# A change to a kernel

A Trainium2 kernel in raw Bass. Each change is traced through the code before it is run; then its result is given, and at the end why.

## The inputs

From the reference program:

~~~python
kernel_name = 'mk_flamingo_gated_d1_seqx_r8_07eef5'
~~~

The reference program's inputs, by name, type and shape:

~~~text
x: float32 [4, 256, 256]
ctx_512: float32 [4, 1601, 64]
g_xattn: float32 [1]
g_ffn: float32 [1]
L0_xattn_Wq: float32 [2048, 256]
L0_xattn_w_kc_q: float32 [16, 128, 192]
L0_xattn_w_kc_kv: float32 [16, 128, 64]
L0_xattn_W_qr: float32 [16, 192, 64]
L0_xattn_W_kr: float32 [16, 64, 64]
L0_xattn_Wo: float32 [256, 2048]
L0_ffn_w1: float32 [1024, 256]
L0_ffn_g1: float32 [256]
L0_ffn_w2: float32 [1024, 256]
L0_ffn_g2: float32 [256]
L0_ffn_w3: float32 [256, 1024]
L0_ffn_g3: float32 [1024]
~~~

## The kernel

This version passes the check below. Parts that the changes do not touch are left out, as marked.

~~~python
from contextlib import ExitStack
import numpy as np
import concourse.bass as bass
from concourse import mybir
F32 = mybir.dt.float32
F32R = mybir.dt.float32r
BF16 = mybir.dt.bfloat16
ALU = mybir.AluOpType
ACT = mybir.ActivationFunctionType
AX = mybir.AxisListType
P = 128
BATCH, SEQ, DIM = 4, 256, 256
TOK = BATCH * SEQ
NT = TOK // P
L, DC = 1601, 64
HEADS, HK, DCQ, R = 16, 128, 192, 64
HP = HEADS // 2
FF = 1024
# ... lines 19 to 24 left out
MAXW = [402, 400, 400, 400]
MAXO = [0, 402, 802, 1202]
KB = 96
# ... lines 28 to 35 stand in the diff
def chunks_of(k):
    return [c for c in (2 * k, 2 * k + 1) if c < NC]
def flamingo_block(nc, x, ctx_in, cos_in, sin_in, wq, kcqT, wqr, wkrT, kckv, woT, w1, w2, w3,
                   g1, g2, g3, gx, gf, ident_in, out):
    with ExitStack() as stack:
        def sb(name, shape, dt=F32):
            return stack.enter_context(nc.sbuf_tensor(name, shape, dt))
        def sem(name):
            return stack.enter_context(nc.semaphore(name))
        ps = stack.enter_context(nc.psum_tensor("ps", [P, 8, 512], F32))
        kA = sb("kA", [P, BATCH, LE], F32R)
        kB = sb("kB", [KB, BATCH, LE], F32R)
# ... lines 48 to 52 left out
        A_now = sb("A_now", [P, 2, 2, P])
# ... lines 54 to 56 left out
        ctxT = sb("ctxT", [P, HP, TOK])
# ... lines 58 to 62 left out
        identb = sb("identb", [P, P], BF16)
        ones = sb("ones", [P, P])
        x_sb = sb("x_sb", [P, NT, DIM])
        stats = sb("stats", [P, NT, 6])
        mv = sb("mv", [P, NT, 2])
        rs = sb("rs", [P, 8, NT])
        gates = sb("gates", [P, 2])
        wq_sb = ctxT[:, 0:4, :].rearrange("p a t -> p (a t)").rearrange("p (h c) -> p h c", h=HEADS)
        kcqT_sb = ctxT[0:96, 4:8, :].rearrange("p a t -> p (a t)").rearrange("p (q h k) -> p q h k", q=2, h=HEADS)
        flat = prob[:, :, :].rearrange("p a t -> p (a t)")
        wqr_sb = flat[0:96, 0:2048].rearrange("p (q h r) -> p q h r", q=2, h=HEADS)
        wkrT_sb = flat[0:64, 2048:3072].rearrange("p (h d) -> p h d", h=HEADS)
# ... lines 75 to 81 stand in the diff
        khl = scratch[0:CH, 2560:2560 + 2 * 1664].rearrange("p (s c e d) -> p s c e d", s=2, c=NC, e=2)
        xn = prob[:, 3, :].rearrange("p (t d) -> p t d", d=DIM)
# ... lines 84 to 105 stand in the diff
        hg = ctxT
        one = sb("one", [P, 96])
        psb = ps[:, :, :].bitcast(BF16)
# ... lines 109 to 115 left out
        late_in = sem("late_in")
        fold_out_in = sem("fold_out_in")
        gates_in = sem("gates_in")
        gains_in = sem("gains_in")
# ... lines 120 to 125 left out
        gate_tanh = sem("gate_tanh")
# ... lines 127 to 129 left out
        dve_chain = sem("dve_chain")
        act_chain = sem("act_chain")
        pool_chain = sem("pool_chain")
        var_ready = sem("var_ready")
# ... lines 134 to 153 left out
        norm_done = sem("norm_done")
        b_filled = sem("b_filled")
        b_drained = sem("b_drained")
        y_filled = sem("y_filled")
        y_done = sem("y_done")
        s_part = sem("s_part")
        s_all = sem("s_all")
        s_copied = sem("s_copied")
        tern_ready = sem("tern_ready")
        scale_ready = sem("scale_ready")
        q12_ready = sem("q12_ready")
        qT_filled = sem("qT_filled")
        qT_ready = sem("qT_ready")
        up_filled = sem("up_filled")
        silu_done = sem("silu_done")
# ... lines 169 to 189 left out
        def _(sp):
            sp.dma_start(x_sb[:], x.rearrange("(t p) d -> p t d", p=P)).then_inc(x_in, 16)
            sp.dma_start(ident[:], ident_in).then_inc(ident_loaded, 16)
            sp.dma_start(cos_sb, cos_in).then_inc(tables_in, 16)
            sp.dma_start(sin_sb, sin_in).then_inc(tables_in, 16)
            sp.wait_ge(kv_cleared, 1)
            def load_ctx(b):
                sp.dma_start(kv[:, b, 0:NC - 1, :],
                             ctx_in[b, 0:CH * (NC - 1), :].rearrange("(c p) d -> p c d", p=CH)).then_inc(ctx_loaded[b], 16)
                sp.dma_start(kv[0:LAST, b, NC - 1, :], ctx_in[b, CH * (NC - 1):L, :]).then_inc(ctx_loaded[b], 16)
            load_ctx(0)
            sp.dma_start(kcqT_sb, kcqT).then_inc(fold_in, 16)
            sp.dma_start(wqr_sb, wqr).then_inc(fold_in, 16)
            sp.dma_start(wkrT_sb, wkrT).then_inc(fold_in, 16)
            load_ctx(1)
            sp.dma_start(wq_sb, wq).then_inc(wq_in, 16)
            load_ctx(2)
            load_ctx(3)
            sp.dma_start(gates[:, 0:1], gx.partition_broadcast(P)).then_inc(gates_in, 16)
            sp.dma_start(gates[:, 1:2], gf.partition_broadcast(P)).then_inc(gates_in, 16)
            sp.wait_ge(setup_filled, last_fold1 + 1)
            sp.dma_start(woT_sb, woT).then_inc(fold_out_in, 16)
# ... lines 212 to 220 stand in the diff
            sp.dma_start(g3_b, g3.partition_broadcast(P)).then_inc(gains_in, 16)
            for t in range(NT):
                sp.wait_ge(y_out, t + 1)
                sp.dma_start(out[t * P:(t + 1) * P, :], o_sb[:, t % 2, :]).then_inc(stored[t % 2], 16)
            for i in range(2):
                sp.wait_ge(stored[i], 16 * NT // 2)
        def project_queries(pe, hp, b, item, staged):
            if staged is not None:
                pe.wait_ge(a_staged, staged)
            if not isinstance(item, int) or item > 1:
                pe.wait_ge(ring_drained, item - 1)
            for h in range(2):
                for c in range(2):
                    last = nc.tensor.matmul(ps[:, 4, h * SEQ:(h + 1) * SEQ], A_now[:, c, h, :],
                                            xnT[:, c, b * SEQ:(b + 1) * SEQ], start=(h == 0 and c == 0),
                                            stop=(c == 1), skip_group_check=True)
            last.then_inc(ring_filled, 1)
        def max_scores(pe, b, n, item):
            t, w = divmod(n, 4)
            j = 1 + n
            if not isinstance(item, int) or item > 1:
                pe.wait_ge(ring_drained, item - 1)
            nc.tensor.matmul(ps[:, 4 + j % 2, 0:MAXW[w]], qA[:, b % 2, t * P:(t + 1) * P],
                             kA[:, b, MAXO[w]:MAXO[w] + MAXW[w]], start=True, stop=True).then_inc(ring_filled, 1)
        def bias_rows(pe, unit, item):
            pe.wait_ge(m_split, unit + 1)
            pe.wait_ge(ring_drained, item - 1)
            for t in range(4):
                last = nc.tensor.matmul(ps[64:67, 5, t * P:(t + 1) * P], mparts[:, t, 0:3], identb[:],
                                        start=(t == 0), stop=True, skip_group_check=True)
            last.then_inc(ring_filled, 1)
        def take_queries(dve, b, unit, item, link):
            dve.wait_ge(ring_filled, item + 1)
            link(nc.vector.tensor_copy(qA[:, b % 2, :], ps[:, 4, :]))
            nc.vector.tensor_tensor(qB[0:DC, b % 2, :], ps[0:DC, 4, :], qA[0:DC, b % 2, :].bitcast(F32),
                                    ALU.subtract).then_inc(ring_drained, 1)
        def take_max(dve, n, item):
            t, w = divmod(n, 4)
            dve.wait_ge(ring_filled, item + 1)
            nc.vector.reduce_max(mx16[:, t, w:w + 1], ps[:, 4 + (1 + n) % 2, 0:MAXW[w]], AX.X).then_inc(ring_drained, 1)
        def split_max(dve, drained, link):
            dve.wait_ge(ring_drained, drained)
            link(nc.vector.tensor_reduce(mx[:], mx16[:], AX.X, ALU.max, negate=True))
            link(nc.vector.tensor_copy(mparts[:, :, 0], mx[:]))
            link(nc.vector.tensor_tensor(mrest[:], mx[:], mparts[:, :, 0], ALU.subtract))
            link(nc.vector.tensor_copy(mparts[:, :, 1], mrest[:]))
            nc.vector.tensor_tensor(mparts[:, :, 2], mrest[:], mparts[:, :, 1], ALU.subtract).then_inc(m_split, 1)
# ... lines 268 to 274 stand in the diff
            def __call__(self, ins):
                self.n += 1
                ins.then_inc(self.s, 1)
                self.eng.wait_ge(self.s, self.base + self.n)
        def rotate(eng, engine, b, rot, link):
            eng.wait_ge(ctx_loaded[b], 32)
            half = DC // 2
            k0 = kv[:, b, :, :]
            link(engine.tensor_tensor(rot[:, :, 0:half], k0[:, :, half:DC], sin_sb[:, :, 0:half], ALU.mult))
            link(engine.tensor_tensor(rot[:, :, half:DC], k0[:, :, 0:half], sin_sb[:, :, half:DC], ALU.mult))
            link(engine.tensor_tensor(k0, k0, cos_sb, ALU.mult))
            return engine.tensor_tensor(k0, k0, rot, ALU.add)
# ... lines 287 to 289 left out
        def row_stats(dve, link, src, n):
            for t in range(NT):
                last = nc.vector.bn_stats(stats[:, t, :], src[:, t, :])
            link(last)
            for t in range(NT):
                last = nc.vector.bn_aggr(mv[:, t, :], stats[:, t, :])
            link(last)
            inverse_root(dve, link, mv[:, :, 1], LN_EPS, n)
        def inverse_root(dve, link, v, eps, n):
            nc.vector.tensor_scalar(rs[:, 0, :], v, eps, None, ALU.add).then_inc(var_ready, 1)
            dve.wait_ge(sqrt_ready, n)
            link(nc.vector.reciprocal(rs[:, 2, :], rs[:, 1, :]))
            link(nc.vector.tensor_tensor(rs[:, 3, :], rs[:, 2, :], rs[:, 2, :], ALU.mult))
            link(nc.vector.tensor_tensor(rs[:, 3, :], rs[:, 3, :], rs[:, 0, :], ALU.mult))
# ... lines 304 to 327 stand in the diff
            for t in range(NT):
                if t >= 2:
                    pe.wait_ge(silu_done, t - 1)
                    pe.wait_ge(h_done, t - 1)
                for i in range(2):
# ... lines 333 to 364 stand in the diff
                act.wait_ge(qT_filled, t + 1)
                nc.scalar.activation(qT12[:, :, :, t * P:(t + 1) * P],
                                     psb[:, t, 0:4 * P].rearrange("p (i c k) -> p i c k", i=2, c=2), ACT.Copy).then_inc(qT_ready, 1)
            def square(t):
                act.wait_ge(h_done, t + 1)
                if t:
                    act.wait_ge(sq_done, t)
                nc.scalar.activation(junk, h_sb[:, t % 2, :], ACT.Square, accum_out=one[:, 64 + t:65 + t]).then_inc(sq_done, 1)
            for t in range(NT):
                act.wait_ge(up_filled, t + 1)
                act.wait_ge(scale_ready, 1)
# ... lines 376 to 408 stand in the diff
            link(nc.vector.tensor_scalar(one[:, 24:27], one[:, 24:27], 0.5, None, ALU.mult))
            nc.vector.tensor_tensor(one[:, 32:35], one[:, 8:11], one[:, 12:15], ALU.mult).then_inc(tanh_in, 1)
            dve.wait_ge(tanh_in, 1)
            link(nc.vector.reciprocal(one[:, 32:35], one[:, 32:35]))
            dve.wait_ge(tanh_out, 1)
            link(nc.vector.tensor_tensor(one[:, 28:31], one[:, 4:7], one[:, 28:31], ALU.subtract))
            link(nc.vector.tensor_tensor(one[:, 28:31], one[:, 28:31], one[:, 32:35], ALU.mult))
            link(nc.vector.tensor_tensor(one[:, 32:35], one[:, 24:27], one[:, 28:31], ALU.add))
        def row_scales(link, root, amax, gain, mul, back):
            link(nc.vector.tensor_tensor(back, root, amax, ALU.mult))
            link(nc.vector.tensor_scalar(back, back, 1e-4, 1.0 / 127.0, ALU.max, ALU.mult))
# ... lines 420 to 454 stand in the diff
                dve.wait_ge(silu_done, t + 1)
                if t >= 2:
                    dve.wait_ge(sq_done, t - 1)
                    dve.wait_ge(hg_done, t - 1)
                nc.vector.scalar_tensor_tensor(h_sb[:, t % 2, :],
                                               ps[:, UPB(t, 1, 0):UPB(t, 1, 0) + 2, :].rearrange("p a n -> p (a n)"),
                                               one[:, 80 + t:81 + t], up[:, t % 2, :], ALU.mult, ALU.mult).then_inc(h_done, 1)
                if t:
                    dve.wait_ge(hg_done, t)
                    nc.vector.tensor_reduce(one[:, 47 + t:48 + t], hg[:, t - 1, :], AX.X, ALU.max, apply_absolute_value=True)
            dve.wait_ge(hg_done, NT)
# ... lines 466 to 472 stand in the diff
                dve.wait_ge(down_filled, t + 1)
                if t >= 2:
                    dve.wait_ge(stored[t % 2], 16 * (t // 2))
                nc.vector.scalar_tensor_tensor(o_sb[:, t % 2, :], ps[:, 2 + t % 2, 0:DIM], rs[:, 7, t:t + 1],
                                               y_sb[:, t, :], ALU.mult, ALU.add).then_inc(y_out, 1)
            for t in range(NT):
                link(nc.vector.tensor_scalar(hg[:, t, :], hg[:, t, :], rs[:, 6, t:t + 1], MAGIC, ALU.mult, ALU.add))
                if t >= 2:
                    dve.wait_ge(q3T_filled, t - 1)
                nc.vector.tensor_scalar(q3[:, t % 2, :], hg[:, t, :], MAGIC, 127.0, ALU.subtract, ALU.min).then_inc(q3_ready, 1)
# ... lines 483 to 485 left out
        def feed_forward_pool(pool):
            pool.wait_ge(gains_in, 48)
            for t in range(NT):
                pool.wait_ge(h_done, t + 1)
                nc.gpsimd.tensor_tensor(hg[:, t, :], h_sb[:, t % 2, :], g3_b, ALU.mult).then_inc(hg_done, 1)
        @block.tensor
        def _(pe):
# ... lines 493 to 496 left out
            for n, it in enumerate(items):
# ... lines 498 to 534 left out
                else:
# ... lines 536 to 538 left out
                    for h in range(4):
                        last = nc.tensor.matmul(ps[:, bank, h * P:(h + 1) * P], wq_sb[:, 4 * g + h, c * P:(c + 1) * P],
# ... lines 541 to 545 left out
            pe.wait_ge(ones_set, 1)
            project_queries(pe, 0, 0, 0, 1)
            pe.wait_ge(ring_drained, 1)
# ... lines 549 to 554 stand in the diff
                if k == 0 and not (isinstance(hp, int) and hp == 0 and b < 2):
                    pe.wait_ge(norm_done, u - 1)
                for c in chunks_of(k):
                    for h in range(2):
                        last = nc.tensor.matmul(ps[64 * h:64 * h + 64, 6 + b % 2, 0:SEQ], kv[0:rows(c), b, c, :],
# ... lines 560 to 566 left out
            def denominators(hp, b):
                u = 4 * hp + b
                pe.wait_ge(den_summed, u + 1)
                for h in range(2):
# ... lines 571 to 595 stand in the diff
                    for c in chunks_of(k):
                        o = ps[0:rows(c), 2 * ((7 * b + k) % 2) + c % 2, :]
                        nc.tensor.matmul(o, kA[:, b, c * CH:c * CH + rows(c)], qA[:, b % 2, :], start=True, stop=False)
                    slot(0)
                    if k == 0:
                        pe.wait_ge(ring_drained, 72 * hp + 18 * b + 18)
                    for c in chunks_of(k):
                        o = ps[0:rows(c), 2 * ((7 * b + k) % 2) + c % 2, :]
                        last = nc.tensor.matmul(o, kB[:, b, c * CH:c * CH + rows(c)], qB[:, b % 2, :], start=False, stop=True)
                    last.then_inc(scores_ready, 1)
                    slot(1)
                    if k > 0:
                        weighted_sum(hp, b, k - 1, slot)
                    elif has_prev:
                        weighted_sum(*prev, GROUPS - 1, slot)
# ... lines 611 to 625 stand in the diff
        @block.scalar
        def _(act):
            act.wait_ge(var_ready, 1)
            nc.scalar.activation(rs[:, 1, :], rs[:, 0, :], ACT.Sqrt).then_inc(sqrt_ready, 1)
            link = Links(act, act_chain)
            for n, it in enumerate(items):
                act.wait_ge(setup_filled, n + 1)
                bank = n % 8
                if it[0] == "x":
                    last = nc.scalar.activation(
                        xnT[:, :, 2 * it[1] * P:(2 * it[1] + 2) * P].rearrange("p c (t k) -> p t c k", t=2),
                        ps[:, bank, :].rearrange("p (t c k) -> p t c k", t=2, c=2), ACT.Copy)
# ... lines 638 to 647 left out
                elif it[0] == "fold2":
                    g = it[1]
                    src = ps[:, bank, 0:4 * DC].rearrange("p (h d) -> p h d", h=4)
                    link(nc.scalar.activation(m2[:, 4 * (g % 2):4 * (g % 2) + 4, 0, :], src, ACT.Copy))
                    last = nc.scalar.activation(m2[:, 4 * (g % 2):4 * (g % 2) + 4, 1, :], src, ACT.Copy)
                elif it[0] == "fold_out":
                    if it[1] == 0:
                        act.wait_ge(rotated, 2)
                    last = nc.scalar.activation(B_all[:, 2 * it[1]:2 * it[1] + 2, :],
                                                ps[:, bank, :].rearrange("p (a o) -> p a o", a=2), ACT.Copy)
                else:
                    _, g, c = it
                    last = nc.scalar.activation(
                        A_all[:, 2 * g:2 * g + 2, c * 256:(c + 1) * 256],
                        ps[:, bank, :].rearrange("p (a n) -> p a n", a=2), ACT.Copy)
                last.then_inc(setup_drained, 1)
            def stage(hp):
                nc.scalar.activation(A_now[:].rearrange("p c h n -> p (c h n)"), A_all[:, hp, :] if isinstance(hp, int)
                                     else A_all[:, bass.ds(hp, 1), :].rearrange("p a n -> p (a n)"),
# ... lines 667 to 672 stand in the diff
                    act.wait_ge(scores_ready, G + 1)
                    if not (isinstance(hp, int) and G < 4):
                        act.wait_ge(pv_done, G - 3)
                        j = 7 * b + k - 4
                        pb, pk = divmod(j, 7)
                        act.wait_ge(p_summed, 24 * hp + 6 * pb + max(pk - 1, 0) + 1)
                    n, w = (CH, 2) if k < GROUPS - 1 else (LAST, 1)
# ... lines 680 to 686 stand in the diff
                unit(0, b, True)
            with act.Fori(1, HP - 1) as hp:
                for b in range(4):
# ... lines 690 to 695 stand in the diff
            link = Links(dve, dve_chain)
            nc.vector.memset(ones[:], 1.0).then_inc(const_set, 1)
            nc.vector.memset(qB[64:KB, :, :].bitcast(F32), 0.0).then_inc(const_set, 1)
            dve.wait_ge(ident_loaded, 16)
            nc.vector.tensor_copy(identb[:], ident[:]).then_inc(const_set, 1)
            dve.wait_ge(x_in, 16)
            row_stats(dve, link, x_sb, 1)
            for half in range(2):
                if half:
                    dve.wait_ge(setup_filled, 2)
                for t in range(4 * half, 4 * half + 4):
# ... lines 707 to 710 left out
            for b in range(BATCH):
# ... lines 712 to 719 left out
                nc.vector.tensor_tensor(khl[:, b % 2, :, 1, :].bitcast(F32R), k0, khl[:, b % 2, :, 0, :],
                                        ALU.subtract).then_inc(keys_split, 1)
# ... lines 722 to 724 left out
            take_queries(dve, 0, 0, 0, link)
            for n in range(16):
# ... lines 727 to 748 stand in the diff
                if piece == 0:
                    dve.wait_ge(den_ready, u + 1)
                if piece < 4:
                    ins = nc.vector.reciprocal(recip[:, piece * w:(piece + 1) * w],
                                               ps[:, 6 + b % 2, SEQ + piece * w:SEQ + (piece + 1) * w])
                    if piece == 3:
                        link(ins)
                else:
# ... lines 757 to 776 stand in the diff
        @block.gpsimd
        def _(pool):
# ... lines 779 to 783 left out
            for b in (1, 3):
                rotate(pool, nc.gpsimd, b, rot_pool, Links(pool, pool_chain, 3 * (b // 2))).then_inc(rotated, 1)
                pool.wait_ge(rotated, b // 2 + 1)
            def unit(hp, b):
                u = 4 * hp + b
                acc = psumrow[0:CH, b % 2, :]
                first = isinstance(hp, int) and hp == 0
                for k in range(1, GROUPS):
                    G = 28 * hp + 7 * b + k
                    n, w = (CH, 2 * COLS) if k < GROUPS - 1 else (LAST, COLS)
                    pool.wait_ge(exp_done, G + 1)
                    cur = prob[0:n, (7 * b + k) % 4, 0:w]
                    if k == 1:
                        if not (first and b < 2):
                            pool.wait_ge(den_ready, u - 1)
                        prv = prob[0:n, (7 * b) % 4, 0:w]
                    else:
                        pool.wait_ge(p_summed, 24 * hp + 6 * b + k - 1)
                        prv = acc[0:n, 0:w]
                    nc.gpsimd.tensor_tensor(acc[0:n, 0:w], prv, cur, ALU.add).then_inc(p_summed, 1)
                pool.wait_ge(p_summed, 24 * hp + 6 * b + 6)
                nc.gpsimd.tensor_tensor(acc[:, 0:COLS], acc[:, 0:COLS], acc[:, COLS:2 * COLS], ALU.add).then_inc(den_summed, 1)
# ... lines 806 to 856 left out
~~~

## The check

Each version is built for the chip and then run in the instruction-level simulator with its race detector on. The run must end, and the outputs must be finite and agree with the reference within bounds. A version can fail by a data race, a semaphore race, a deadlock, NaN or inf, wrong values, a read of memory that it has not written, or a refusal by the build. The simulator fills memory that was never written with NaN and refuses most reads of bytes that still belong to an earlier tile. The race detector takes semaphore waits and drains, with what follows from them, as order. Queue order serves between TensorE's matmuls and transposes, except in the row-tile case below; on another engine it does not order a compute instruction's write after an earlier compute instruction's read, whatever the distance. It also counts as data races, when nothing orders them, two engines on one PSUM bank and 32-partition quadrant, reads included; two matmuls from different row tiles of one tiling mode into one bank and quadrant; and two Pool instructions in which different Q7 cores both read or both write the same 16 partitions, the cores being counted from each operand's start partition. A wait on an engine's compute instruction covers its earlier compute instructions. Most reads of SBUF or PSUM bytes last written under another tensor's name are refused, padding included.

## Change 1, to the kernel above

~~~diff
--- before.py
+++ after.py
@@ -28,8 +28,8 @@
 LN_EPS, RMS_EPS = 1e-5, 1e-8
 MAGIC = 12582912.0
 ATANH_HALF = 0.5493061443340549
-MAX_AT = [(1, 0), (1, 1), (1, 2), (1, 3), (2, 0), (2, 1), (2, 2), (2, 3), (3, 0), (3, 1), (3, 3), (4, 0), (4, 2), (4, 3),
-          (5, 0), (5, 2)]
+MAX_AT = [(0, 3), (1, 0), (1, 1), (1, 2), (1, 3), (2, 0), (2, 1), (2, 2), (2, 3), (3, 0), (3, 1), (3, 3), (4, 0), (4, 2),
+          (4, 3), (5, 0)]
 RING_ITEMS = 18
 def rows(c):
     return LAST if c == NC - 1 else CH
@@ -75,7 +75,7 @@
         flat2 = psumrow[:, :, :].rearrange("p a t -> p (a t)")
         m1T = flat2[0:64, 0:1024].rearrange("p (s h k) -> p s h k", s=2, h=4)
         m2 = flat2[:, 1024:2048].rearrange("p (h e d) -> p h e d", h=8, e=2)
-        scratch = sb("scratch", [P, 6400])
+        scratch = sb("scratch", [P, 7168])
         cos_sb = scratch[0:CH, 0:832].rearrange("p (c d) -> p c d", c=NC)
         sin_sb = scratch[0:CH, 832:1664].rearrange("p (c d) -> p c d", c=NC)
         rot = scratch[0:CH, 1664:2496].rearrange("p (c d) -> p c d", c=NC)
@@ -84,22 +84,20 @@
         woT_sb = ctxT[:, 4:8, :].rearrange("p a t -> p (a t)").rearrange("p (h o) -> p h o", h=HEADS)
         kckv_sb = ctxT[:, 3, :].rearrange("p (h d) -> p h d", h=HEADS)
         B_all = sb("B_all", [P, HP, DIM])
-        o_sb = sb("o_sb", [P, 2, DIM])
+        o_sb = A_now[:].rearrange("p c h n -> p c (h n)")
         rot_pool = B_all[0:CH, :, :].rearrange("p a o -> p (a o)")[:, 0:832].rearrange("p (c d) -> p c d", c=NC)
-        w1_sb = scratch[:, 0:2048]
-        w2_sb = scratch[:, 2048:4096]
-        w3_sb = scratch[:, 4096:6144]
+        raw = [scratch[:, o:o + 2048] for o in (0, 2048, 4096)]
         xnT_flat = xnT[:, :, :].rearrange("p c t -> p (c t)")
         g1_b, g2_b, g3_b = xnT_flat[:, 0:256], xnT_flat[:, 256:512], xnT_flat[:, 512:1536]
         z = xnT_flat[:, 1536:2048].rearrange("p (s d) -> p s d", s=2)
         A_flat = A_all[:, :, :].rearrange("p a n -> p (a n)")
-        tern = A_flat[:, 0:3072].bitcast(BF16).rearrange("p (w n) -> p w n", w=3)
-        q3T = A_flat[:, 3072:4096].bitcast(BF16).rearrange("p (s c k) -> p s c k", s=2, c=8)
-        y_sb = flat2.rearrange("p (t d) -> p t d", t=NT)
-        ag = flat.rearrange("p (t i d) -> p t i d", t=NT, i=2)
-        qT12 = scratch[:, 0:2048].bitcast(BF16).rearrange("p (i c k) -> p i c k", i=2, c=2)
-        q12 = scratch[:, 2048:4096].bitcast(BF16).rearrange("p (t i d) -> p t i d", t=NT, i=2)
-        h_sb = scratch[:, 4096:6144].rearrange("p (s f) -> p s f", s=2)
+        tern = [scratch[:, o:o + 1024].bitcast(BF16) for o in (6144, 0, 1024)]
+        q3T = A_flat[:, 2048:3072].bitcast(BF16).rearrange("p (s c k) -> p s c k", s=2, c=8)
+        y_sb = scratch[:, 2048:4096].rearrange("p (t d) -> p t d", t=NT)
+        ag = A_flat.rearrange("p (t i d) -> p t i d", t=NT, i=2)
+        qT12 = scratch[:, 4096:6144].bitcast(BF16).rearrange("p (i c k) -> p i c k", i=2, c=2)
+        q12 = flat2[:, 0:2048].bitcast(BF16).rearrange("p (t i d) -> p t i d", t=NT, i=2)
+        h_sb = A_flat[:, 0:2048].rearrange("p (s f) -> p s f", s=2)
         up = flat[:, 0:2048].rearrange("p (s f) -> p s f", s=2)
         junk = flat[:, 2048:3072]
         q3 = flat[:, 3072:4096].bitcast(BF16).rearrange("p (s f) -> p s f", s=2)
@@ -212,9 +210,9 @@
             sp.wait_ge(setup_filled, last_fold3 + 1)
             sp.dma_start(kckv_sb, kckv).then_inc(fold_out_in, 16)
             sp.wait_ge(setup_filled, item_no[("keys", BATCH - 1, 3)] + 1)
-            sp.dma_start(w1_sb, w1).then_inc(late_in, 16)
-            sp.dma_start(w2_sb, w2).then_inc(late_in, 16)
-            sp.dma_start(w3_sb, w3).then_inc(late_in, 16)
+            sp.dma_start(raw[0], w1).then_inc(late_in, 16)
+            sp.dma_start(raw[1], w2).then_inc(late_in, 16)
+            sp.dma_start(raw[2], w3).then_inc(late_in, 16)
             sp.wait_ge(ring_filled, RING_ITEMS * (4 * HP - 1) + 1)
             sp.dma_start(g1_b, g1.partition_broadcast(P)).then_inc(gains_in, 16)
             sp.dma_start(g2_b, g2.partition_broadcast(P)).then_inc(gains_in, 16)
@@ -268,7 +266,8 @@
         def take_bias(dve, b, item):
             dve.wait_ge(ring_filled, item + 1)
             nc.vector.tensor_copy(qB[64:67, b % 2, :], ps[64:67, 5, :]).then_inc(ring_drained, 1)
-        NORM_AT = [7, 8, 10, 11, 12]
+        NORM_AT = [8, 9, 10, 11, 12]
+        UNIT_LINKS = 1 + 4 + 1
         class Links:
             def __init__(self, eng, s, base=0):
                 self.eng, self.s, self.base, self.n = eng, s, base, 0
@@ -304,24 +303,33 @@
             link(nc.vector.tensor_scalar(rs[:, 3, :], rs[:, 3, :], -0.5, 1.5, ALU.mult, ALU.add))
             link(nc.vector.tensor_tensor(rs[:, 4, :], rs[:, 2, :], rs[:, 3, :], ALU.mult))
         UPB = lambda t, i, half: 4 * (t % 2) + 2 * i + half
+        W_BANK = 2 * (6 % 2) + 1
+        Y_AT = [(0, 3), (1, 3), (2, 2), (3, 3), (5, 3), (6, 3)]
         def weight_sums(pe):
             pe.wait_ge(s_part, 1)
-            nc.tensor.matmul(ps[:, 4, 0:4], ones[:], one[:, 0:4], start=True, stop=True).then_inc(s_all, 1)
+            nc.tensor.matmul(ps[:, W_BANK, 0:4], ones[:], one[:, 0:4], start=True, stop=True).then_inc(s_all, 1)
+        def attention_out(pe, t):
+            if t == 0:
+                pe.wait_ge(norm_done, 4 * HP - 3)
+            if t >= 2:
+                if t % 2 == 0:
+                    pe.wait_ge(norm_done, 4 * HP - 3 + t // 2)
+                pe.wait_ge(y_done, t - 1)
+            for hp in range(HP):
+                last = nc.tensor.matmul(ps[:, 4 + t % 2, 0:DIM], ctxT[:, hp, t * P:(t + 1) * P], B_all[:, hp, :],
+                                        start=(hp == 0), stop=(hp == HP - 1))
+            last.then_inc(y_filled, 1)
         def feed_forward_pe(pe):
-            pe.wait_ge(norm_done, 4 * HP)
-            for t in range(NT):
+            attention_out(pe, 6)
+            attention_out(pe, 7)
+            for t in range(NT):
+                pe.wait_ge(q12_ready, t + 1)
                 if t >= 4:
-                    pe.wait_ge(y_done, t - 3)
-                for hp in range(HP):
-                    last = nc.tensor.matmul(ps[:, t % 4, 0:DIM], ctxT[:, hp, t * P:(t + 1) * P], B_all[:, hp, :],
-                                            start=(hp == 0), stop=(hp == HP - 1))
-                last.then_inc(y_filled, 1)
-            for t in range(NT):
-                pe.wait_ge(q12_ready, t + 1)
+                    pe.wait_ge(qT_ready, t - 3)
                 for i in range(2):
                     for c in range(2):
                         j = 2 * i + c
-                        last = nc.tensor.transpose(psb[:, t, j * P:(j + 1) * P], q12[:, t, i, c * P:(c + 1) * P], identb[:])
+                        last = nc.tensor.transpose(psb[:, t % 4, j * P:(j + 1) * P], q12[:, t, i, c * P:(c + 1) * P], identb[:])
                 last.then_inc(qT_filled, 1)
             pe.wait_ge(qT_ready, NT)
             pe.wait_ge(tern_ready, 3)
@@ -333,32 +341,35 @@
                     for half in range(2):
                         for c in range(2):
                             last = nc.tensor.matmul(ps[:, UPB(t, i, half), :], qT12[:, i, c, t * P:(t + 1) * P],
-                                                    tern[:, i, c * FF + half * 512:c * FF + (half + 1) * 512],
+                                                    tern[i][:, c * FF + half * 512:c * FF + (half + 1) * 512],
                                                     start=(c == 0), stop=(c == 1))
                 last.then_inc(up_filled, 1)
             pe.wait_ge(h_done, NT)
-            for t in range(NT):
+            def turn(t):
                 pe.wait_ge(q3_ready, t + 1)
                 if t >= 2:
                     pe.wait_ge(q3T_ready, t - 1)
                 for c in range(8):
                     last = nc.tensor.transpose(psb[:, t % 2, c * P:(c + 1) * P], q3[:, t % 2, c * P:(c + 1) * P], identb[:])
                 last.then_inc(q3T_filled, 1)
+            turn(0)
+            for t in range(NT):
+                if t + 1 < NT:
+                    turn(t + 1)
                 pe.wait_ge(q3T_ready, t + 1)
                 if t >= 2:
                     pe.wait_ge(y_out, t - 1)
                 for c in range(8):
                     last = nc.tensor.matmul(ps[:, 2 + t % 2, 0:DIM], q3T[:, t % 2, c, :],
-                                            tern[:, 2, c * DIM:(c + 1) * DIM], start=(c == 0), stop=(c == 7))
+                                            tern[2][:, c * DIM:(c + 1) * DIM], start=(c == 0), stop=(c == 7))
                 last.then_inc(down_filled, 1)
-        def feed_forward_act(act):
-            act.wait_ge(gates_in, 32)
-            nc.scalar.activation(one[:, 44:46], gates[:], ACT.Tanh).then_inc(gate_tanh, 1)
+        def weight_logarithms(act):
             act.wait_ge(ln_in, 1)
             nc.scalar.activation(one[:, 16:24], one[:, 8:16], ACT.Ln).then_inc(ln_out, 1)
+        def feed_forward_act(act):
             act.wait_ge(tanh_in, 1)
             nc.scalar.activation(one[:, 28:31], one[:, 24:27], ACT.Tanh).then_inc(tanh_out, 1)
-            for n in range(2):
+            for n in range(4):
                 act.wait_ge(var_ready, 2 + n)
                 nc.scalar.activation(rs[:, 1, :], rs[:, 0, :], ACT.Sqrt).then_inc(sqrt_ready, 1)
             for t in range(NT):
@@ -376,33 +387,37 @@
                 if t >= 2:
                     act.wait_ge(h_done, t - 1)
                 nc.scalar.activation(up[:, t % 2, :], ps[:, UPB(t, 0, 0):UPB(t, 0, 0) + 2, :].rearrange("p a n -> p (a n)"),
-                                     ACT.Silu, scale=rs[:, 5, t:t + 1]).then_inc(silu_done, 1)
+                                     ACT.Silu, scale=rs[:, 7, t:t + 1]).then_inc(silu_done, 1)
                 if t:
                     square(t - 1)
             square(NT - 1)
-            act.wait_ge(var_ready, 4)
+            act.wait_ge(var_ready, 6)
             nc.scalar.activation(rs[:, 1, :], rs[:, 0, :], ACT.Sqrt).then_inc(sqrt_ready, 1)
             for t in range(NT):
                 act.wait_ge(q3T_filled, t + 1)
                 if t >= 2:
                     act.wait_ge(down_filled, t - 1)
                 nc.scalar.activation(q3T[:, t % 2, :, :].rearrange("p c k -> p (c k)"), psb[:, t % 2, :], ACT.Copy).then_inc(q3T_ready, 1)
-        def ternary(dve, link):
-            dve.wait_ge(late_in, 48)
-            for w, src in enumerate((w1_sb, w2_sb, w3_sb)):
-                last = nc.vector.tensor_reduce(one[:, w:w + 1], src, AX.X, ALU.add, apply_absolute_value=True)
-            link(last)
-            nc.vector.memset(one[:, 3:4], 0.0).then_inc(s_part, 1)
+        def absolute_sum(dve, link, w):
+            if w == 0:
+                dve.wait_ge(late_in, 48)
+                link(nc.vector.memset(one[:, 0:4], 0.0))
+            ins = nc.vector.tensor_reduce(one[:, w:w + 1], raw[w], AX.X, ALU.add, apply_absolute_value=True)
+            if w == 2:
+                ins.then_inc(s_part, 1)
+        def thresholds(dve, link):
             dve.wait_ge(s_all, 1)
-            link(nc.vector.tensor_scalar(one[:, 4:8], ps[:, 4, 0:4], 1.0 / (FF * DIM), None, ALU.mult))
+            ins = nc.vector.tensor_scalar(one[:, 4:8], ps[:, W_BANK, 0:4], 1.0 / (FF * DIM), None, ALU.mult)
+            ins.then_inc(s_copied, 1)
+            dve.wait_ge(s_copied, 1)
             link(nc.vector.tensor_scalar(one[:, 36:39], one[:, 4:7], RMS_EPS, ATANH_HALF, ALU.add, ALU.mult))
             link(nc.vector.tensor_scalar(one[:, 40:43], one[:, 36:39], -1.0, None, ALU.mult))
-            nc.vector.tensor_scalar(one[:, 8:12], one[:, 4:8], 1.0, None, ALU.add)
+            link(nc.vector.tensor_scalar(one[:, 8:12], one[:, 4:8], 1.0, None, ALU.add))
             nc.vector.tensor_scalar(one[:, 12:16], one[:, 4:8], -1.0, 1.0, ALU.mult, ALU.add).then_inc(ln_in, 1)
-            for w, src in enumerate((w1_sb, w2_sb, w3_sb)):
-                link(nc.vector.tensor_scalar(tern[:, w, :], src, one[:, 40 + w:41 + w], None, ALU.is_lt))
-                nc.vector.scalar_tensor_tensor(tern[:, w, :], src, one[:, 36 + w:37 + w], tern[:, w, :],
-                                               ALU.is_gt, ALU.subtract).then_inc(tern_ready, 1)
+        def ternary(dve, link, w):
+            link(nc.vector.tensor_scalar(tern[w], raw[w], one[:, 40 + w:41 + w], None, ALU.is_lt))
+            nc.vector.scalar_tensor_tensor(tern[w], raw[w], one[:, 36 + w:37 + w], tern[w],
+                                           ALU.is_gt, ALU.subtract).then_inc(tern_ready, 1)
         def arctanh(dve, link):
             dve.wait_ge(ln_out, 1)
             link(nc.vector.tensor_tensor(one[:, 24:27], one[:, 16:19], one[:, 20:23], ALU.subtract))
@@ -420,35 +435,40 @@
             link(nc.vector.reciprocal(mul, back))
             link(nc.vector.tensor_tensor(mul, mul, root, ALU.mult))
             link(nc.vector.tensor_scalar(back, back, gain, None, ALU.mult))
-        def feed_forward_dve(dve, link):
-            dve.wait_ge(gate_tanh, 1)
-            for t in range(NT):
+        def attention_rows(dve, link, lo, hi):
+            for t in range(lo, hi):
                 dve.wait_ge(y_filled, t + 1)
-                nc.vector.scalar_tensor_tensor(y_sb[:, t, :], ps[:, t % 4, 0:DIM], one[:, 44:45], x_sb[:, t, :],
+                nc.vector.scalar_tensor_tensor(y_sb[:, t, :], ps[:, 4 + t % 2, 0:DIM], one[:, 44:45], x_sb[:, t, :],
                                                ALU.mult, ALU.add).then_inc(y_done, 1)
+                dve.wait_ge(y_done, t + 1)
+                link(nc.vector.bn_stats(stats[:, t, :], y_sb[:, t, :]))
+                link(nc.vector.bn_aggr(mv[:, t, :], stats[:, t, :]))
                 if t == 0:
-                    arctanh(dve, link)
-            dve.wait_ge(y_done, NT)
-            row_stats(dve, link, y_sb, 2)
+                    dve.wait_ge(gains_in, 48)
+                nc.vector.scalar_tensor_tensor(ag[:, t, 0, :], y_sb[:, t, :], mv[:, t, 0:1], g1_b, ALU.subtract, ALU.mult)
+                link(nc.vector.scalar_tensor_tensor(ag[:, t, 1, :], y_sb[:, t, :], mv[:, t, 0:1], g2_b,
+                                                    ALU.subtract, ALU.mult))
+                last = nc.vector.tensor_reduce(one[:, 48 + t:57 + t:8], ag[:, t, :, :], AX.X, ALU.max,
+                                               apply_absolute_value=True)
+            link(last)
+        def quantise_rows(dve, link, lo, hi, n):
+            inverse_root(dve, link, mv[:, :, 1], LN_EPS, n)
             link(nc.vector.tensor_copy(rs[:, 5, :], rs[:, 4, :]))
             link(nc.vector.tensor_tensor(rs[:, 6, :], rs[:, 5, :], rs[:, 5, :], ALU.mult))
             link(nc.vector.tensor_tensor(rs[:, 6, :], rs[:, 6, :], mv[:, :, 1], ALU.mult))
-            inverse_root(dve, link, rs[:, 6, :], RMS_EPS, 3)
-            dve.wait_ge(gains_in, 48)
-            for t in range(NT):
-                link(nc.vector.tensor_scalar(z[:, t % 2, :], y_sb[:, t, :], mv[:, t, 0:1], rs[:, 5, t:t + 1],
-                                             ALU.subtract, ALU.mult))
-                nc.vector.tensor_tensor(ag[:, t, 0, :], z[:, t % 2, :], g1_b, ALU.mult)
-                link(nc.vector.tensor_tensor(ag[:, t, 1, :], z[:, t % 2, :], g2_b, ALU.mult))
-                last = nc.vector.tensor_reduce(one[:, 48 + t:57 + t:8], ag[:, t, :, :], AX.X, ALU.max,
-                                               apply_absolute_value=True)
-            link(last)
-            row_scales(link, rs[:, 4, :], one[:, 48:56], one[:, 32:33], rs[:, 6, :], rs[:, 5, :])
-            row_scales(link, rs[:, 4, :], one[:, 56:64], one[:, 33:34], one[:, 72:80], one[:, 80:88])
-            for t in range(NT):
+            inverse_root(dve, link, rs[:, 6, :], RMS_EPS, n + 1)
+            link(nc.vector.tensor_tensor(rs[:, 4, :], rs[:, 4, :], rs[:, 5, :], ALU.mult))
+            t8 = slice(lo, hi)
+            for i, (mul, back) in enumerate(((rs[:, 6, t8], rs[:, 7, t8]), (one[:, 72 + lo:72 + hi], one[:, 80 + lo:80 + hi]))):
+                row_scales(link, rs[:, 4, t8], one[:, 48 + 8 * i + lo:48 + 8 * i + hi], one[:, 32 + i:33 + i], mul, back)
+            for t in range(lo, hi):
                 nc.vector.tensor_scalar(ag[:, t, 0, :], ag[:, t, 0, :], rs[:, 6, t:t + 1], MAGIC, ALU.mult, ALU.add)
                 link(nc.vector.tensor_scalar(ag[:, t, 1, :], ag[:, t, 1, :], one[:, 72 + t:73 + t], MAGIC, ALU.mult, ALU.add))
                 nc.vector.tensor_scalar(q12[:, t, :, :], ag[:, t, :, :], MAGIC, 127.0, ALU.subtract, ALU.min).then_inc(q12_ready, 1)
+        def feed_forward_dve(dve, link):
+            quantise_rows(dve, link, 0, 6, 2)
+            attention_rows(dve, link, 6, 8)
+            quantise_rows(dve, link, 6, 8, 4)
             nc.vector.memset(one[:, 95:96], 0.0).then_inc(scale_ready, 1)
             for t in range(NT):
                 dve.wait_ge(up_filled, t + 1)
@@ -466,7 +486,7 @@
             link(nc.vector.tensor_reduce(one[:, 47 + NT:48 + NT], hg[:, NT - 1, :], AX.X, ALU.max, apply_absolute_value=True))
             dve.wait_ge(sq_done, NT)
             link(nc.vector.tensor_scalar(rs[:, 6, :], one[:, 64:72], 1.0 / FF, None, ALU.mult))
-            inverse_root(dve, link, rs[:, 6, :], RMS_EPS, 4)
+            inverse_root(dve, link, rs[:, 6, :], RMS_EPS, 6)
             row_scales(link, rs[:, 4, :], one[:, 48:56], one[:, 34:35], rs[:, 6, :], rs[:, 7, :])
             link(nc.vector.tensor_scalar(rs[:, 7, :], rs[:, 7, :], one[:, 45:46], None, ALU.mult))
             def result(t):
@@ -549,6 +569,7 @@
             for n in range(16):
                 max_scores(pe, 0, n, 1 + n)
             bias_rows(pe, 0, 17)
+            project_queries(pe, 0, 1, 18, None)
             def weighted_sum(hp, b, k, slot):
                 u, G = 4 * hp + b, 28 * hp + 7 * b + k
                 pe.wait_ge(exp_done, G + 1)
@@ -571,25 +592,26 @@
                     last = nc.tensor.matmul(ps[64 * h:64 * h + 64, 6 + b % 2, SEQ:2 * SEQ], ones[0:CH, 0:DC],
                                             psumrow[0:CH, b % 2, h * SEQ:(h + 1) * SEQ], start=True, stop=True)
                 last.then_inc(den_ready, 1)
-            def unit(hp, b, has_prev, has_next):
+            def unit(hp, b, has_prev=True, has_next=True, has_after=True, extra=None):
                 u = 4 * hp + b
                 prev = (hp, b - 1) if b else (hp - 1, 3)
                 nb = (b + 1) % 4
                 item = 72 * hp + 18 * (b + 1)
                 for k in range(GROUPS):
                     def slot(i, k=k):
-                        if has_next:
-                            if (k, i) == (0, 1):
-                                project_queries(pe, hp, nb, item, hp + 2 if b == 3 else None)
-                            if (k, i) == (1, 0):
+                        if has_next and (k, i) in MAX_AT:
+                            n = MAX_AT.index((k, i))
+                            if n == 0:
                                 pe.wait_ge(ring_drained, item + 1)
-                            if (k, i) in MAX_AT:
-                                n = MAX_AT.index((k, i))
-                                max_scores(pe, nb, n, item + 1 + n)
-                            if (k, i) == (6, 2):
-                                bias_rows(pe, u + 1, item + 17)
+                            max_scores(pe, nb, n, item + 1 + n)
+                        if has_next and (k, i) == (5, 3):
+                            bias_rows(pe, u + 1, item + 17)
+                        if has_after and (k, i) == (6, 3):
+                            project_queries(pe, hp, (b + 2) % 4, item + 18, hp + 2 if b == 2 else None)
                         if has_prev and (k, i) == (2, 3):
                             denominators(*prev)
+                        if extra:
+                            extra(k, i)
                     G = 28 * hp + 7 * b + k
                     if not (isinstance(hp, int) and G < 2):
                         pe.wait_ge(exp_done, G - 1)
@@ -611,15 +633,22 @@
                     else:
                         slot(2)
                         slot(3)
-            unit(0, 0, False, True)
-            for b in range(1, 4):
-                unit(0, b, True, True)
+            def last_slots(b):
+                def extra(k, i):
+                    if (b, k, i) == (0, 6, 3):
+                        weight_sums(pe)
+                    if (b, k, i) == (1, 0, 3):
+                        pe.wait_ge(s_copied, 1)
+                    if b == 3 and (k, i) in Y_AT:
+                        attention_out(pe, Y_AT.index((k, i)))
+                return extra
+            for b in range(4):
+                unit(0, b, has_prev=b > 0)
             with pe.Fori(1, HP - 1) as hp:
                 for b in range(4):
-                    unit(hp, b, True, True)
+                    unit(hp, b)
             for b in range(4):
-                unit(HP - 1, b, True, b < 3)
-            weight_sums(pe)
+                unit(HP - 1, b, has_next=b < 3, has_after=b < 2, extra=last_slots(b))
             weighted_sum(HP - 1, 3, GROUPS - 1, lambda i: None)
             denominators(HP - 1, 3)
             feed_forward_pe(pe)
@@ -667,6 +696,8 @@
                                      ACT.Copy).then_inc(a_staged, 1)
             act.wait_ge(setup_drained, len(items))
             stage(0)
+            act.wait_ge(gates_in, 32)
+            nc.scalar.activation(one[:, 44:46], gates[:], ACT.Tanh).then_inc(gate_tanh, 1)
             def unit(hp, b, has_next):
                 for k in range(GROUPS):
                     G = 28 * hp + 7 * b + k
@@ -680,7 +711,7 @@
                     s = 2 * ((7 * b + k) % 2)
                     nc.scalar.activation(prob[0:n, (7 * b + k) % 4, 0:w * COLS],
                                          ps[0:n, s:s + w, :].rearrange("p a c -> p (a c)"), ACT.Exp).then_inc(exp_done, 1)
-                    if b == 2 and k == 3 and has_next:
+                    if b == 2 and k == 1 and has_next:
                         act.wait_ge(ring_filled, 72 * hp + 18 * 3 + 1)
                         stage(hp + 1)
             for b in range(4):
@@ -690,6 +721,8 @@
                     unit(hp, b, True)
             for b in range(4):
                 unit(HP - 1, b, False)
+                if b == 2:
+                    weight_logarithms(act)
             feed_forward_act(act)
         @block.vector
         def _(dve):
@@ -727,22 +760,23 @@
                 take_max(dve, n, 1 + n)
             split_max(dve, 17, link)
             take_bias(dve, 0, 17)
-            base = link.n
-            def unit(hp, b, has_prev, has_next, link):
+            take_queries(dve, 1, 1, 18, link)
+            def unit(hp, b, link, has_prev=True, has_next=True, has_after=True, extra=None):
                 u = 4 * hp + b
                 prev = (hp, b - 1) if b else (hp - 1, 3)
-                nb = (b + 1) % 4
                 item = 72 * hp + 18 * (b + 1)
-                if has_next:
-                    take_queries(dve, nb, u + 1, item, link)
                 for n in range(16):
                     if has_next:
                         take_max(dve, n, item + 1 + n)
                     if has_prev and n in NORM_AT:
                         normalise(dve, *prev, link, NORM_AT.index(n))
+                    if extra and n == 5:
+                        extra()
                 if has_next:
                     split_max(dve, item + 17, link)
-                    take_bias(dve, nb, item + 17)
+                    take_bias(dve, (b + 1) % 4, item + 17)
+                if has_after:
+                    take_queries(dve, (b + 2) % 4, u + 2, item + 18, link)
             def normalise(dve, hp, b, link, piece):
                 u = 4 * hp + b
                 w = SEQ // 4
@@ -757,20 +791,26 @@
                     dst = (ctxT[:, hp, b * SEQ:(b + 1) * SEQ] if isinstance(hp, int)
                            else ctxT[:, bass.ds(hp, 1), b * SEQ:(b + 1) * SEQ].rearrange("p a n -> p (a n)"))
                     nc.vector.tensor_tensor(dst, ps[:, 6 + b % 2, 0:SEQ], recip[:], ALU.mult).then_inc(norm_done, 1)
-            unit(0, 0, False, True, link)
+            unit(0, 0, link, has_prev=False)
             for b in range(1, 4):
-                unit(0, b, True, True, link)
-            first = link.n - base
-            per = first + 1
+                unit(0, b, link, extra=lambda: absolute_sum(dve, link, b - 1))
+            per = 4 * UNIT_LINKS
             with dve.Fori(1, HP - 1) as hp:
-                looped = Links(dve, dve_chain, hp * per + (base - 1))
+                looped = Links(dve, dve_chain, hp * per + (link.n - per))
                 for b in range(4):
-                    unit(hp, b, True, True, looped)
+                    unit(hp, b, looped)
                 assert looped.n == per
-            link.n = base - 1 + per * (HP - 1)
-            for b in range(4):
-                unit(HP - 1, b, True, b < 3, link)
-            ternary(dve, link)
+            link.n += per * (HP - 2)
+            unit(HP - 1, 0, link)
+            thresholds(dve, link)
+            unit(HP - 1, 1, link, extra=lambda: ternary(dve, link, 0))
+            unit(HP - 1, 2, link, has_after=False, extra=lambda: ternary(dve, link, 1))
+            attention_rows(dve, link, 0, 1)
+            for piece in range(5):
+                normalise(dve, HP - 1, 2, link, piece)
+            ternary(dve, link, 2)
+            attention_rows(dve, link, 1, 6)
+            arctanh(dve, link)
             for piece in range(5):
                 normalise(dve, HP - 1, 3, link, piece)
             feed_forward_dve(dve, link)
~~~

### Trace

1. Hunks in order.
- `MAX_AT` starts at (0,3).
- `scratch` grows to 7168 columns. `o_sb` moves into `A_now`, `tern` and `y_sb` into `scratch`, `ag`/`h_sb` into `A_all`, where `q3T` shifts to columns 2048:3072, `q12` into `psumrow`, and `qT12` to scratch 4096:6144.
- `NORM_AT` shifts, and `UNIT_LINKS` is 6.
- The weight sum goes to bank 1 and `attention_out` to banks 4/5, partly inside the last unit.
- Transposes use `t % 4`, and `turn` runs one ahead.
- ACT gets four Sqrts, with Ln and gate Tanh earlier.
- The DVE tail splits into `attention_rows` and `quantise_rows`.
- `project_queries` runs two units ahead, and `stage` moves to k=1.
- Link bases are recomputed.

2. Ring numbering. The prologue has items 0..17, then projects item 18. Unit u (item = 18(u+1)) fills item+1..item+16, bias item+17, then item+18 at (6,3). DVE drains in that order: 16 maxima, `take_bias`, `take_queries`. Project waits `ring_drained` item+17, so n=15 (bank 4) is drained, while the bias being drained is in bank 5. Max n=0 uses bank 5 and waits item+1, which covers that bias and the new qA. The counts agree.

3. Does `take_queries` for u+2 overwrite qA/qB of unit u, which has the same parity? The project is issued at (6,3), after all kA and kB matmuls of k=6. Its `ring_filled` covers earlier TensorE instructions, since matmuls complete in program order according to the Trainium skill's TensorE page. The overwrite is ordered.

4. A_now. `stage(hp+1)` waits `ring_filled` 72hp+55, which is item 72hp+54, projected in unit b=1: the last read of hp's A_now. The b=2 projection waits `a_staged` hp+2, supplied by ACT at b=2, k=1. In hp=7 PE projects for b=0,1, and DVE takes after b=0,1. The two match. SP's gain loads wait for 559, the last projection, so xnT is free.

5. Link counts. In hp=0, unit 0 has 5 (no normalise), unit 1 has 6 plus the memset link, and units 2 and 3 have 6 each: 24. `per` is 24. At hp=1 the base is `link.n`; six trips add 6*24, which matches `link.n += per * (HP - 2)`.

6. DVE/PE order. PE issues n=8 at (2,3) and then the denominators. DVE takes n=8 and then waits `den_ready`. PE does not wait for more than n=6 at n=8. No cycle.

7. Bank 1 for the weights. At unit 28, k=6, the scores use bank 0 only (one chunk). Bank 1 was last filled at k=4, and k=6 waits `exp_done` G-1, which covers k=4. The next use is unit 29, k=1 (8%2=0), after `s_copied` at (1,0,3). The DVE read in between is closed on both sides.

8. Is slot(3) called at k=0, when `weighted_sum(*prev, 6)` has one chunk? MAX_AT n=0, Y_AT t=0 and the `s_copied` wait all need it. The slot calls of `weighted_sum` are in lines left out; `unit` prints `slot(3)` for the case without a previous unit. If it were skipped the ring would stall, but the printed lines do not show that.

9. Attention output in unit (7,3). t=0 waits `norm_done` 29, so b=0 is complete. Banks 4/5 are free because k=0 waited for every ring drain. t=2 waits 30 and y_done 1; t=4 waits 31 and y_done 3. DVE runs row 0, normalises b=2 after the denominators at (2,3), then ternary 2, then rows 1..5. PE t=2 at (2,2) needs only y_done 1, so (2,3) is reached. Rows 6 and 7 wait for 32 and y_done 5, 6. No cycle.

10. The removed `dve.wait_ge(gate_tanh, 1)`: who orders `one[:, 44:46]`? Tanh precedes every Exp on ACT. `exp_done` goes to Pool `den_summed`, PE `den_ready`, then DVE normalise, and a wait covers earlier instructions. The Tanh's write is ordered before row 0.

11. Sqrt counts. DVE raises `var_ready` to 2,3,4,5 and 6, and ACT matches with four and one. PE's transpose t=4 waits `qT_ready` 1 while ACT waits var 4. That needs rows 6 and 7, which PE issued before any transpose. DVE does not wait for transposes, so it completes. Banks 0..3 are free: the final weighted sum waited for the last Exp.

12. Memory reuse.
- tern[1] and tern[2] cover raw[0], read by ternary 0; split links follow it.
- y_sb covers raw[1], read by ternary 1 at n=5 of (7,2); `split_max` waits cover that read.
- qT12 covers raw[2], read before `q12_ready`.
- ag covers A_all after stage(7), ordered by way of the ring.
- h_sb covers ag rows 0..3; `up_filled` follows eight `q12_ready`.
- q12 covers psumrow after `den_ready` 32.
- o_sb covers A_now after its last project.
- tern[0] is written before it is read.
- Growth is 3072-2048 = 1024 bytes, which is small.

13. Values. `ag` is now (y-mean)*g, and both roots are multiplied into rs[:,4]. `back` is root*amax and `mul` is root/back, the same algebra. The up scale moves to rs[:,7], and Silu reads rs[:,7]. The second `quantise_rows` rewrites rs rows 0..6 in full but only columns 6:8 of row 7, so the first six back-scales survive. mv rows 6 and 7 hold old finite statistics in the first pass.

14. `turn` one ahead. PE turn(t+1) waits `q3_ready` t+2 and `q3T_ready` t. ACT copy t-1 waits for down(t-3), already issued. DVE's calls of `result` are left out (483 to 485); calling `result(t-1)` after q3 t leaves no cycle. The bank pairs 0/1 and 2/3 stay apart.

15. Weighing. No certain fault was found on the printed lines. The riskiest new access is the qA/qB overwrite two units ahead, closed by the projection's `ring_filled` after the k=6 scores. What remains is the unseen slot(3) at k=0 and the unseen `result` calls, either of which would give a hang. The forecast is a pass.

Verdict before the run: it passes the check (chance of passing: 78 in 100).

### Result

The version produced NaN or inf.

~~~text
NonfiniteError: ps has 108 nan elements, 0.164794921875%
~~~

## Why change 1 failed

Another version passed the same check. Against the failing version:

~~~diff
--- before.py
+++ after.py
@@ -375,7 +375,7 @@
             for t in range(NT):
                 act.wait_ge(qT_filled, t + 1)
                 nc.scalar.activation(qT12[:, :, :, t * P:(t + 1) * P],
-                                     psb[:, t, 0:4 * P].rearrange("p (i c k) -> p i c k", i=2, c=2), ACT.Copy).then_inc(qT_ready, 1)
+                                     psb[:, t % 4, 0:4 * P].rearrange("p (i c k) -> p i c k", i=2, c=2), ACT.Copy).then_inc(qT_ready, 1)
             def square(t):
                 act.wait_ge(h_done, t + 1)
                 if t:
~~~

`attention_out` and the transposes are fine. The fault is a producer and consumer that use different banks.

PE now writes `psb[:, t % 4, j * P:(j + 1) * P]`, but the unchanged ACT copy still reads `psb[:, t, 0:4 * P]`. They agree for t = 0..3. At t = 4 PE fills bank 0 and ACT reads bank 4. The last write there was `attention_out(pe, 6)`, into `ps[:, 4 + t % 2, 0:DIM]`: 256 fp32 columns, exactly the 512 bf16 columns the copy covers.

Read as bf16, the low half of each fp32 is close to random bits. About one in 256 has an all-ones exponent, so about 127 of 32768 would be NaN. The message gives 108, and 108/65536 is 0.164794921875%, so the operand has 128 × 512 elements. It names neither instruction nor bank, so the t = 4 copy is likely.

The rule comes from the code: a reader must name the bank its producer filled. The repair, `psb[:, t % 4, 0:4 * P]`, is a cure. The old kernel used index `t` on both sides. A chip would be harmed too: by the code, ACT copies attention bytes in place of quantised activations (not run).

The trace in hindsight. Step 11 went wrong. It checked the counts (`qT_ready` 1 for t = 4) and that "Banks 0..3 are free", so it tested when the banks are reused, and never which bank the consumer reads. Step 1 had noted "Transposes use `t % 4`". The consumer was printed between two hunks, untouched: `psb[:, t, 0:4 * P].rearrange("p (i c k) -> p i c k", i=2, c=2), ACT.Copy)`. Putting t = 4 into both lines gives bank 0 written and bank 4 read. Step 9 already had `attention_out` in banks 4/5, so the stale contents were in view.

Step 12 followed `qT12` as memory, but not the source of its copy. Step 15 therefore wrongly found no certain fault, and put the remaining risk in the ring and in unseen calls. The counts of the other steps, among them 24 links, `ring_filled` 559 and 1024 bytes of growth, recount correctly and do not touch the fault.

To carry over. When a change alters a bank index on the writing side, put the first trip past the new modulus into every reader of that buffer, including lines the diff leaves alone; matching semaphore counts do not show matching banks.
